# A change to a kernel

A Trainium2 kernel in raw Bass. Each change is traced through the code before it is run; then its result is given, and at the end why.

## The inputs

From the reference program:

~~~python
kernel_name = 'mk_recurrent_d2_jaxref_r8_3048f7'
~~~

The reference program's inputs, by name, type and shape:

~~~text
L0_attn_x: float32 [16, 512, 128]
L0_attn_w_in: float32 [256, 128]
L0_attn_b_in: float32 [256]
L0_attn_w_a: float32 [128, 1, 32]
L0_attn_b_a: float32 [128]
L0_attn_w_b: float32 [128, 1, 32]
L0_attn_b_b: float32 [128]
L0_attn_w_out: float32 [128, 256]
L0_attn_b_out: float32 [128]
L0_ffn_wqkv: float32 [2, 128, 1536]
L0_ffn_q_scale: float32 [2, 64]
L0_ffn_k_scale: float32 [2, 64]
L0_ffn_wo: float32 [2, 512, 128]
L0_ffn_ln_g: float32 [2, 128]
L0_ffn_ln_b: float32 [2, 128]
L0_ffn_w1: float32 [2, 128, 682]
L0_ffn_b1: float32 [2, 682]
L0_ffn_w2: float32 [2, 341, 128]
L0_ffn_b2: float32 [2, 128]
L1_attn_Wq: float32 [128, 128]
L1_attn_bq: float32 [128]
L1_attn_Wk: float32 [128, 128]
L1_attn_bk: float32 [128]
L1_attn_Wv: float32 [128, 128]
L1_attn_bv: float32 [128]
L1_attn_Wo: float32 [128, 128]
L1_attn_bo: float32 [128]
L1_ffn_gamma_x: float32 [128]
L1_ffn_gamma_slot: float32 [128]
L1_ffn_slot_embeds: float32 [8, 64, 128]
L1_ffn_w1: float32 [128, 512]
L1_ffn_w2: float32 [512, 128]
~~~

## The kernel

This version passes the check below. Parts that the changes do not touch are left out, as marked.

~~~python
import math
from contextlib import ExitStack
import numpy as np
import concourse.bass as bass
from concourse import mybir
F32 = mybir.dt.float32
BF16 = mybir.dt.bfloat16
I32 = mybir.dt.int32
ALU = mybir.AluOpType
ACT = mybir.ActivationFunctionType
AX = mybir.AxisListType.X
NB = 16
T = 512
NT = 4
C = 128
# ... lines 16 to 18 left out
class Queue:
# ... lines 20 to 22 left out
    def put(self, fn, waits=(), inc=None, step=1):
# ... lines 24 to 37 left out
    def emit(self, engine):
        for need, fn, inc, step in self.items:
# ... lines 40 to 44 left out
            if inc is not None:
                ins.then_inc(inc.handle, step)
class Program:
    def __init__(self, nc, ctx):
        self.nc, self.ctx = nc, ctx
        self.pe, self.dve, self.act, self.pool, self.sp = (Queue() for _ in range(5))
        self.ps = ctx.enter_context(nc.psum_tensor("ps", [128, 8, 512], F32))
        self.psb = self.ps[:, :, :].bitcast(BF16)
        self.free = [[] for _ in range(8)]
        self.names = 0
    def sem(self, name):
        return Sem(self.ctx.enter_context(self.nc.semaphore(name)))
    def sb(self, name, shape, dt=F32):
        return self.ctx.enter_context(self.nc.sbuf_tensor(name, shape, dt))
    def phase(self, name):
        self.P, self.V, self.A, self.G = (self.sem(f"{e}_{name}") for e in ("pe", "dve", "act", "pool"))
        self.name = name
    def mm(self, fn, *waits, inc=False):
        return self.pe.put(fn, waits, self.P if inc else None)
    def v(self, fn, *waits):
        return self.dve.put(fn, waits, self.V)
    def a(self, fn, *waits):
        return self.act.put(fn, waits, self.A)
    def g(self, fn, *waits):
        return self.pool.put(fn, waits, self.G)
    def dma(self, queue, sem, out, in_, *waits):
        return queue.put(lambda e: e.dma_start(out, in_), waits, sem, 16)
    def matmul(self, out, lhsT, rhs, *waits, start=True, stop=True, inc=False, skip=False):
        return self.mm(lambda e: e.matmul(out, lhsT, rhs, start=start, stop=stop, skip_group_check=skip),
                       *waits, inc=inc)
    def flip(self, out, in_, ident, *waits, inc=False):
        return self.mm(lambda e: e.transpose(out, in_, ident), *waits, inc=inc)
    def join(self, sems):
        for q in (self.pe, self.dve, self.act, self.pool, self.sp):
            q.put(None, [(s, s.count) for s in sems if s.count])
    def rsqrt_steps(self, y, v, s, *waits):
# ... lines 81 to 86 left out
        last = list(waits)
        def step(fn):
            last[:] = [self.v(fn, *last)]
            return last[0]
        return [lambda fn=fn: step(fn) for fn in fns]
    def rsqrt(self, y, v, s, *waits):
        for step in self.rsqrt_steps(y, v, s, *waits):
            t = step()
        return t
def bc(ap, *dims):
    for axis, count in dims:
        ap = ap.unsqueeze(axis)
        shape = list(ap.shape)
        shape[axis] = count
        ap = ap.to_broadcast(shape)
    return ap
def normalise(p, src, dst, st, mv, vt, rs, tmp, *waits, src_waits=()):
    last = None
    for c in range(NT):
        last = p.v(lambda e, c=c: e.bn_stats(st[:, c, :], src(c)), *waits, *src_waits)
    for c in range(NT):
        agg = p.v(lambda e, c=c: e.bn_aggr(mv[:, c, :], st[:, c, :]), last)
    t = p.v(lambda e: e.tensor_scalar(vt[:, :], mv[:, :, 1], 1e-5, None, ALU.add), agg)
    t = p.rsqrt(rs[:, :], vt[:, :], tmp[:, :], t)
    for c in range(NT):
        done = p.v(lambda e, c=c: e.tensor_scalar(dst(c), src(c), mv[:, c, 0:1], rs[:, c:c + 1],
                                                  ALU.subtract, ALU.mult), t)
    return done
def tiles(ap):
    return ap.rearrange("p (c t) -> p c t", c=NT)
def phase_norm(p, x, ident, ident_in, R, Z, winT, bin_b, weights_in):
    p.phase("norm")
    load = [p.sem(f"x_in{i}") for i in range(3)]
    with ExitStack() as c2:
        def sb(name, shape, dt=F32):
            return c2.enter_context(p.nc.sbuf_tensor(name, shape, dt))
        xin = sb("a_xin", [128, 3, NT, C])
        xn = sb("a_xn", [128, 2, NT, C])
        XS = sb("a_xs", [128, 2, T])
        st, mv = sb("a_st", [128, NT, 6]), sb("a_mv", [128, NT, 2])
        vt, rs, tmp = sb("a_vt", [128, NT]), sb("a_rs", [128, NT]), sb("a_tmp", [128, NT])
        zero = p.v(lambda e: e.memset(R[64:128, :, 0:1], 0.0))
        normed, turned, copied, proj, spread, zdone = {}, {}, {}, {}, {}, {}
        def norm(b):
            i = b % 3
            got = p.dma(p.sp, load[i], xin[:, i, :, :], x[b].rearrange("(c p) h -> p c h", p=128),
                        normed.get(b - 3))
            normed[b] = normalise(p, lambda c: xin[:, i, c, :], lambda c: xn[:, b % 2, c, :],
                                  st, mv, vt, rs, tmp, got, turned.get(b - 2))
        def turn(b):
            k = b % 2
            for c in range(NT):
                turned[b] = p.flip(p.ps[:, k, c * 128:(c + 1) * 128], xn[:, k, c, :], ident,
                                   normed[b], ident_in, *p.free[k], inc=(c == NT - 1))
            copied[b] = p.a(lambda e: e.copy(tiles(XS[:, k, :]), tiles(p.ps[:, k, :])[:, :, ::-1]), turned[b],
                            proj.get(b - 2), spread.get(b - 2))
            p.free[k] = [copied[b]]
        def project(b):
# ... lines 145 to 153 left out
            for j in range(2):
                bank = 2 + 2 * k + j
                at = b * NT + 2 * j
# ... lines 157 to 169 left out
def phase_conv(p, taps, Z, bias_b, weights_in):
    p.phase("conv")
    S = 3
    main_in = [p.sem(f"conv_w{i}") for i in range(S)]
    tail_in = [p.sem(f"conv_t{i}") for i in range(S)]
    L = taps.shape[1]
    with ExitStack() as c2:
        def sb(name, shape, dt=F32):
            return c2.enter_context(p.nc.sbuf_tensor(name, shape, dt))
        W = sb("c_w", [128, S, 2, 8, 128])
        W2 = sb("c_w2", [32, S, 2, 8, 32])
        CA = sb("c_ca", [128, 2, 2, 8, 64])
        SG = sb("c_sg", [128, 2, 2, 8, 64])
        used, summed, gated = {}, {}, {}
        for g in range(16):
            i, k = g % S, g % 2
            banks = (2 * (g % 4), 2 * (g % 4) + 1)
            for side in range(2):
                h0 = 128 * side + 8 * g
                src = bass.AP(taps.tensor, h0 * L, [[1, 128], [L, 8], [1, 128]])
                got = p.dma(p.sp, main_in[i], W[:, i, side, :, :], src, used.get(g - S))
# ... lines 191 to 204 left out
            bias = bc(bias_b[:, :].rearrange("p (s h) -> p s h", s=2)[:, :, 8 * g:8 * g + 8], (3, 64))
# ... lines 206 to 214 left out
def phase_mix(p, Z, ident, woutT, bout, S1D, weights_in):
    p.phase("mix")
    so = [p.sem(f"mix_o{i}") for i in range(2)]
    with ExitStack() as c2:
        GT = c2.enter_context(p.nc.sbuf_tensor("m_gt", [128, 2, 2, T], F32))
        S1 = c2.enter_context(p.nc.sbuf_tensor("m_s1", [128, 2, T], F32))
        copied, done, stored = {}, {}, {}
        def turn(b):
            k = b % 2
            for s in range(2):
                bank = 2 * k + s
                for c in range(NT):
                    t = p.flip(p.ps[:, bank, c * 128:(c + 1) * 128],
                               Z[:, 128 * s:128 * s + 128, b * NT + c], ident,
                               *p.free[bank], inc=(c == NT - 1))
            copied[b] = p.a(lambda e: e.copy(GT[:, k], p.ps[:, 2 * k:2 * k + 2, :]), t, done.get(b - 2))
            p.free[2 * k] = p.free[2 * k + 1] = [copied[b]]
# ... lines 232 to 248 left out
def phase_local(p, layer, R, ident, identb, masks, trig, qk_in, wqkv_in, wo_in, weights_in):
# ... lines 250 to 252 left out
    vs_in = [p.sem(f"loc{layer}_vs{i}") for i in range(2)]
    w_sem = p.sem(f"loc{layer}_w")
    with ExitStack() as c2:
        def sb(name, shape, dt=F32):
            return c2.enter_context(p.nc.sbuf_tensor(f"{name}_{layer}", shape, dt))
# ... lines 258 to 261 left out
        QS = sb("l_qs", [128, 2, 64])
# ... lines 263 to 266 left out
        ss, inv, tmp = sb("l_ss", [128, 2, 16]), sb("l_inv", [128, 2, 16]), sb("l_tmp", [128, 16])
        QD = sb("l_qd", [128, 2, 4, NW, 128])
        KT = sb("l_kt", [128, 2, 4, 64 + T])
        VT = sb("l_vt", [128, 2, NT, T])
        VS = sb("l_vs", [128, 2, NT, T])
# ... lines 272 to 275 left out
        p.dma(p.sp, w_sem, WQ[:, :], wqkv_in)
        p.dma(p.sp, w_sem, WO[:, :, :], wo_in.rearrange("(k p) h -> p k h", p=128))
        p.dma(p.sp, w_sem, TC[:, :, :, :], trig[0])
        p.dma(p.sp, w_sem, TS[:, :, :, :], trig[1])
        for s in range(2):
            src = qk_in[s]
            w = p.dma(p.sp, w_sem, QS[:, s, :], bass.AP(src.tensor, src.offset, [[0, 128], [1, 64]]))
# ... lines 283 to 290 left out
        qk, made, squared, sums, inverted, swung, crossed, mixed, chain, lengths = ({} for _ in range(10))
        qput, kput, vput, vshift, qkt = {}, {}, {}, {}, {}
        scored, top, expd, scaled, inverse, turned, ptput, pvd, oput, added = ({} for _ in range(10))
# ... lines 294 to 301 left out
        def square(u):
            k = u % 2
            squared[u] = p.a(lambda e: e.activation(SQ[:, :], RAW[:, u % 3, :], ACT.Square), made[u], sums.get(u - 1))
# ... lines 305 to 368 left out
        def score(i):
# ... lines 370 to 380 left out
            top[i] = p.v(lambda e: e.tensor_reduce(
                nmx[:, k, :], p.ps[:, 4:6, :].rearrange("p a (w t) -> p (a w) t", t=128), AX, ALU.max,
                negate=True), scored[i], expd.get(i - 2))
        def exps(i, half):
            k = i % 2
            for w8 in range(4 * half, 4 * half + 4):
                expd[i] = p.a(lambda e, w8=w8: e.activation(
                    PM[:, k, w8, :], p.ps[:, 4 + w8 // 4, 128 * (w8 % 4):128 * (w8 % 4) + 128], ACT.Exp,
                    bias=nmx[:, k, w8:w8 + 1], accum_out=sm[:, k, w8:w8 + 1]), top[i], turned.get(i - 2))
            p.free[4 + half] = [expd[i]]
        def scale(i):
            k = i % 2
            inverse[i] = p.v(lambda e: e.reciprocal(rc[:, k, :], sm[:, k, :]), expd[i], scaled.get(i - 2))
            scaled[i] = p.g(lambda e: e.tensor_tensor(PM[:, k], PM[:, k], bc(rc[:, k, :], (2, 128)), ALU.mult),
                            inverse[i])
        def turn(i):
# ... lines 397 to 409 left out
        def gather(i):
            b, j = i // 4, i % 4
            s, k = b % 2, i % 2
            for half in range(2):
                bank = 6 + half
                for w_ in range(4):
                    w8 = 4 * half + w_
                    V = (VT if w8 % 2 else VS)[:, s, w8 // 2, 128 * j:128 * j + 128]
# ... lines 418 to 424 left out
        def add(b):
            s = b % 2
            for j in range(4):
                t = p.matmul(p.ps[:, 3, :], WO[:, j, :], OT[:, s, j, :], oput[4 * b + 3, 0],
                             oput[4 * b + 3, 1], *p.free[3], start=(j == 0), stop=(j == 3), inc=(j == 3))
            added[b] = t
            p.v(lambda e: e.tensor_tensor(R[0:64, b, 0:T], p.ps[0:64, 3, :], R[0:64, b, 0:T], ALU.add), t)
            r = p.v(lambda e: e.tensor_tensor(R[64:128, b, 1:T + 1], p.ps[64:128, 3, :],
                                              R[64:128, b, 1:T + 1], ALU.add), t)
            p.free[3] = [r]
        for i in range(-6, steps + 3):
            def at(d, fn, *args):
                if 0 <= i + d < steps:
                    fn(i + d, *args)
# ... lines 439 to 459 left out
    p.join([p.P, p.V, p.A, p.G, w_sem] + vs_in)
def phase_ffn(p, layer, R, ident, w1_in, w2_in, cols_in, weights_in):
    p.phase(f"ffn{layer}")
    w_sem = p.sem(f"ffn{layer}_w")
    M = [128, 128, 85]
    with ExitStack() as c2:
        def sb(name, shape, dt=F32):
            return c2.enter_context(p.nc.sbuf_tensor(f"{name}_{layer}", shape, dt))
        W1 = sb("f_w1", [128, 682])
        W2 = sb("f_w2", [128, 3, 128])
# ... lines 470 to 472 left out
        HT = sb("f_ht", [128, 2, T])
        GG = sb("f_gg", [128, 2, 3, T])
        HH = sb("f_hh", [128, 2, 3, T])
        st, mv = sb("f_st", [128, NT, 6]), sb("f_mv", [128, NT, 2])
        vt, rs, tmp = sb("f_vt", [128, NT]), sb("f_rs", [128, NT]), sb("f_tmp", [128, NT])
        lg_in, lb_in, b1_in, b2_in = cols_in
        p.dma(p.sp, w_sem, W1[:, :], w1_in)
        for col, src in ((lg, lg_in), (lb, lb_in), (b2, b2_in)):
            p.dma(p.sp, w_sem, col[:, :], src.rearrange("(p o) -> p o", o=1))
        for k, m in enumerate(M):
            p.dma(p.sp, w_sem, W2[0:m, k, :], w2_in[128 * k:128 * k + m, :])
            for s in range(2):
                at = 341 * s + 128 * k
                w = p.dma(p.sp, w_sem, b1[0:m, s, k:k + 1], b1_in[at:at + m].rearrange("(p o) -> p o", o=1))
        normed, flipped, put, gate, act_, hid, done = ({} for _ in range(7))
        def norm(b):
            k = b % 2
            for c in range(NT):
                t = p.flip(p.ps[:, 0, 128 * c:128 * c + 128], R[:, b, 128 * c:128 * c + 128], ident,
                           *p.free[0], inc=(c == NT - 1))
            normed[b] = normalise(p, lambda c: p.ps[:, 0, 128 * c:128 * c + 128], lambda c: HN[:, k, c, :],
                                  st, mv, vt, rs, tmp, t, flipped.get(b - 2))
            p.free[0] = [normed[b]]
        def back(b):
            k = b % 2
            for c in range(NT):
                flipped[b] = p.flip(p.ps[:, 0, 128 * c:128 * c + 128], HN[:, k, c, :], ident,
                                    normed[b], *p.free[0], inc=(c == NT - 1))
            put[b] = p.a(lambda e: e.activation(HT[:, k, :], p.ps[:, 0, :], ACT.Identity, bias=lb[:, 0:1],
                                                scale=lg[:, 0:1]), flipped[b], w, done.get(b - 2))
            p.free[0] = [put[b]]
        def up(b):
            k = b % 2
            for n, m in enumerate(M):
                t = p.matmul(p.ps[0:m, 2 + n, :], W1[:, 341 + 128 * n:341 + 128 * n + m], HT[:, k, :], put[b], w,
                             *p.free[2 + n], inc=True)
                gate[b, n] = p.a(lambda e, n=n, m=m: e.activation(
                    GG[0:m, k, n, :], p.ps[0:m, 2 + n, :], ACT.Gelu, bias=b1[0:m, 1, n:n + 1]), t, hid.get((b - 2, 2)))
                p.free[2 + n] = [gate[b, n]]
            for n, m in enumerate(M):
                t = p.matmul(p.ps[0:m, 5 + n, :], W1[:, 128 * n:128 * n + m], HT[:, k, :],
                             *p.free[5 + n], inc=True)
                hid[b, n] = p.v(lambda e, n=n, m=m: e.scalar_tensor_tensor(
                    HH[0:m, k, n, :], p.ps[0:m, 5 + n, :], b1[0:m, 0, n:n + 1], GG[0:m, k, n, :],
                    ALU.add, ALU.mult), t, gate[b, n], done.get(b - 2), w)
                p.free[5 + n] = [hid[b, n]]
        def down(b):
            k = b % 2
            for n, m in enumerate(M):
                done[b] = p.matmul(p.ps[:, 1, :], W2[0:m, n, :], HH[0:m, k, n, :], hid[b, n], *p.free[1],
                                   start=(n == 0), stop=(n == 2), inc=(n == 2))
            for r, o in ((slice(0, 64), 0), (slice(64, 128), 1)):
                t = p.v(lambda e, r=r, o=o: e.scalar_tensor_tensor(
                    R[r, b, o:T + o], p.ps[r, 1, :], b2[r, 0:1], R[r, b, o:T + o], ALU.add, ALU.add), done[b])
            p.free[1] = [t]
        norm(0)
        back(0)
        for b in range(NB):
            if b + 1 < NB:
                norm(b + 1)
            up(b)
            if b + 1 < NB:
# ... lines 535 to 714 stand in the diff
                                        W2[:, n, :], hput[b, n], *p.free[6], start=(n == 0), stop=(n == 3),
                                        inc=(n == 3))
# ... lines 717 to 723 stand in the diff
                                      PR[:, s, :], catA[b, s], prput[b], *p.free[7], start=(s == 0),
                                      stop=(s == 3), inc=(s == 3))
# ... lines 726 to 748 stand in the diff
    H, D, KR = 16, 8, 96
    w_sem = p.sem("full_w")
    qk_out = [p.sem(f"full_qo{i}") for i in range(2)]
    qk_back = [[p.sem(f"full_qb{k}{s}") for s in range(2)] for k in range(3)]
    mx_out = [p.sem(f"full_mo{i}") for i in range(2)]
    mx_back = [p.sem(f"full_mb{i}") for i in range(2)]
    one_in = p.sem("full_one")
    fin_in = [p.sem(f"full_fi{i}") for i in range(2)]
    fin_out = [p.sem(f"full_fo{i}") for i in range(2)]
    with ExitStack() as c2:
        def sb(name, shape, dt=F32):
            return c2.enter_context(p.nc.sbuf_tensor(name, shape, dt))
        WA = sb("h_wa", [128, 4, 128])
        WV = sb("h_wv", [128, 128])
# ... lines 763 to 768 left out
        QS = sb("h_qs", [KR, 3, H, T], BF16)
# ... lines 770 to 783 left out
        X1 = sb("h_x1", [128, 2, NT, C])
        G = sb("h_g", [128, 2, NT, C])
        F = sb("h_f", [128, NT, C])
        for i, (dst, src) in enumerate(((WA[:, :, :], wqk_in), (WV[:, :], wvT_in), (WO[:, :], woT_in),
                                        (cb[:, :], colb_in), (BV[:, :], bvB_in), (BO[:, :], boB_in),
                                        (RC[:, :, :], rope_c), (RT[:, :, :, :], rope_t))):
            w = p.dma(p.sp, w_sem, dst, src)
        z2 = p.g(lambda e: e.memset(VA[:, :, :], 0.0))
        zero = []
        for k in range(3):
            zk = p.v(lambda e, k=k: e.memset(KS[64:KR, k, :, :], 0.0))
            zq = p.g(lambda e, k=k: e.memset(QS[64:KR, k, :, :], 0.0), z2)
            one = p.dma(p.sp, one_in, KS[72:75, k, :, :].rearrange("p h t -> p (h t)"), ones_in, zk)
# ... lines 797 to 801 left out
        maxed, folded, done_out, loads, got, rested, vroped, summed = ({} for _ in range(8))
# ... lines 803 to 818 left out
        def other_parts(b, s):
# ... lines 820 to 827 left out
            for m in range(3):
                for a in range(3):
                    row = 24 * m + 8 * a
                    src = QKD[k, s, m if s == 0 else a].rearrange("(h i) t -> i h t", i=8)
                    last = p.dma(p.sp, qk_back[k][s], dst[row:row + 8, k, :, :], src, split[b, s], *before, *zero[k])
            if s == 0:
                last = p.dma(p.sp, qk_back[k][0], QS[72:75, k, :, :].rearrange("p h t -> p (h t)"), none_in,
# ... lines 835 to 850 left out
        def rope(src, *waits):
            waits += (done_out.get("m4"),)
            for n, (par, tab) in enumerate(((0, 0), (1, 1), (0, 1), (1, 0))):
                t = p.g(lambda e, n=n, par=par, tab=tab: e.tensor_tensor(
                    m4[:, n], src[:, :, :, par::2], bc(RT[:, :, tab, :], (2, H)), ALU.mult), *waits)
            return t
        def maximum(b, u):
# ... lines 858 to 860 left out
            maxed[b] = p.v(lambda e: e.tensor_reduce(mx[:, b % 2, u:u + 1], p.ps[:, bank, :], AX, ALU.max,
                                                     negate=True), sreads[b], folded.get(b - 2))
# ... lines 863 to 878 left out
        def weigh(b, key, n, j):
            k, q, kt, s = b % 3, key // 2, 2 * (key % 2) + n, key % 2
            h, bank = 4 * q + j, 3 + (8 * key + 4 * n + j) % 3
            treads[b] = p.matmul(p.ps[:, bank, :], KS[0:KR, k, h, 128 * kt:128 * kt + 128], QS[0:KR, k, h, :],
                                 folded["in", b], *p.free[bank], inc=True)
            exp_done[b, key, n, j] = p.a(lambda e: e.activation(
                PT[:, s, j, n, :], p.ps[:, bank, :], ACT.Exp, scale=1.0 / math.sqrt(8.0)), treads[b],
                pv_done.get(("k", 8 * b + key - 2)))
            p.free[bank] = [exp_done[b, key, n, j]]
# ... lines 888 to 898 left out
        def divide(b, q):
# ... lines 900 to 936 left out
            t = done_out["add", b] = p.g(lambda e: e.tensor_tensor(X1[:, k], G[:, k], X1[:, k], ALU.add), t)
            done_out["out", b] = p.dma(p.sp, fin_out[k], out[b].rearrange("(c p) h -> p c h", p=128), X1[:, k], t)
        def fetch(b):
            k = b % 2
            p.dma(p.sp, fin_in[k], X1[:, k], X1D[b].rearrange("(c p) h -> p c h", p=128),
                  done_out.get(("out", b - 2)))
            got[b] = p.dma(p.sp, fin_in[k], G[:, k], GD[b].rearrange("(c p) h -> p c h", p=128),
                           done_out.get(("add", b - 2)))
        def gate(b):
            k = b % 2
            t = p.a(lambda e: e.activation(F[:, :], G[:, k], ACT.Tanh), got[b], done_out.get("gated"))
            loads[b] = done_out["gated"] = p.v(lambda e: e.scalar_tensor_tensor(
                G[:, k].rearrange("p c h -> p (c h)"), F[:, :].rearrange("p c h -> p (c h)"), 1.0,
                G[:, k].rearrange("p c h -> p (c h)"), ALU.add, ALU.mult), t)
# ... lines 951 to 955 left out
        def steps_of(b, s, at):
            return [(at[0], lambda: heads(b, s, 0)), (at[1], lambda: heads(b, s, 1)),
                    (at[2], lambda: first_part(b, s)), (at[3], lambda: other_parts(b, s))]
        def aside(b):
            todo = []
            if b + 2 < NB:
                todo += steps_of(b + 2, 0, (2, 5, 8, 11)) + steps_of(b + 2, 1, (22, 28, 31, 34))
            if b + 1 < NB:
                todo += [(36, lambda: values(b + 1)), (50, lambda: fold(b + 1))]
            if b < NB:
                todo += [(20, lambda: fetch(b)), (46, lambda: gate(b))]
                todo += [(at, lambda q=q: divide(b, q)) for q, at in enumerate((26, 42, 58))]
            if b:
                todo += [(10, lambda: divide(b - 1, 3)), (13, lambda: unturn(b - 1)),
# ... lines 970 to 978 left out
        for u in range(80):
            for at, fn in todo:
                if at == u:
                    fn()
            top(0, u)
        for b in range(NB + 1):
            todo = aside(b)
            for slot in range(64 if b < NB else 24):
                key, n, j = slot // 8, slot // 4 % 2, slot % 4
                for at, fn in todo:
                    if at == slot:
                        fn()
                if b < NB:
                    weigh(b, key, n, j)
                    top(b + 1, slot + 16)
                if j == 3 and (b < NB or key == 0) and 8 * b + key:
                    g = 8 * b + key - 1
                    apply(g // 8, g % 8, n)
    p.sp.put(None, [done_out["out", NB - 2], done_out["out", NB - 1]])
def program(nc, x, w_in, b_in, taps, bab, w_out, b_out, wqkv, q_scale, k_scale, wo, ln_g, ln_b, w1, b1, w2, b2,
            wqk, bqk, wvT, bv, woT, bo, gamma_x, gamma_slot, slots, e_w1, e_w2,
            ident, identb, masks, trig, rope_t, rope_c, ones, none, out):
    with ExitStack() as ctx:
        p = Program(nc, ctx)
        R = p.sb("R", [128, NB, T + 1])
        I, IB = p.sb("ident_s", [128, 128]), p.sb("identb_s", [128, 128], BF16)
        MK = p.sb("masks_s", [128, 2, 512], BF16)
        GX, GS = p.sb("gx_s", [128, 128]), p.sb("gs_s", [128, 128])
        w0, w1s = p.sem("const"), p.sem("const_rest")
        def row(ap, n):
            return bass.AP(ap.tensor, ap.offset, [[0, 128], [1, n]])
        def col(ap):
# ... lines 1011 to 1017 stand in the diff
        ready = p.dma(p.sp, w0, I[:, :], ident)
        with ExitStack() as c2:
            def sb(name, shape):
                return c2.enter_context(nc.sbuf_tensor(name, shape, F32))
            Z = sb("Z", [128, 256, 64])
            WI, BI, BAB = sb("win_s", [128, 256]), sb("bin_s", [128, 256]), sb("bab_s", [128, 256])
            WO, BO = sb("wout_s", [128, 2, 128]), sb("bout_s", [128, 1])
            p.dma(p.act, w1s, WI[:, :], w_in)
            p.dma(p.act, w1s, BI[:, :], row(b_in, 256))
            p.dma(p.act, w1s, BAB[:, :], row(bab, 256))
            p.dma(p.act, w1s, WO[:, :, :], w_out.rearrange("(s p) h -> p s h", p=128))
            p.dma(p.act, w1s, BO[:, :], col(b_out))
            p.dma(p.act, w1s, IB[:, :], identb)
            p.dma(p.act, w1s, MK[:, :, :], masks)
            p.dma(p.act, w1s, GX[:, :], row(gamma_x, 128))
            params = p.dma(p.act, w1s, GS[:, :], row(gamma_slot, 128))
            phase_norm(p, x, I[:, :], ready, R, Z, WI, BI, params)
            phase_conv(p, taps, Z, BAB, params)
            phase_mix(p, Z, I[:, :], WO, BO, S1D, params)
        for layer in range(2):
            phase_local(p, layer, R, I[:, :], IB[:, :], MK, trig, (q_scale[layer], k_scale[layer]),
                        wqkv[layer], wo[layer], params)
            phase_ffn(p, layer, R, I[:, :], w1[layer], w2[layer],
                      (ln_g[layer], ln_b[layer], b1[layer], b2[layer]), params)
        p.phase("gamma")
        for g in (GX, GS):
# ... lines 1044 to 1051 stand in the diff
        block = ctx.enter_context(nc.Block())
        block.sync(p.sp.emit)
        block.tensor(p.pe.emit)
        block.vector(p.dve.emit)
        block.scalar(p.act.emit)
        block.gpsimd(p.pool.emit)
def constants():
    n, d, window = 512, 64, 64
    f = np.float32
    half = np.arange(0, d, 2, dtype=f)
    inv = (f(1.0) / f(10000.0) ** (half / f(d))).astype(f)
    t = np.arange(n, dtype=f)
    freqs = t[:, None] * inv[None, :]
    freqs = np.concatenate([freqs, freqs], -1)
    base = (half + f(0.4 * d)) / f(1.4 * d)
    power = (t - n // 2) / f(window // 2)
    scale = (base[None, :] ** power[:, None]).astype(f)
    scale = np.concatenate([scale, scale], -1)
    cos, sin = np.cos(freqs).astype(f), np.sin(freqs).astype(f)
    sin = sin * np.concatenate([-np.ones(32, f), np.ones(32, f)])
    trig = np.stack([np.stack([cos * scale * f(8), cos / scale]), np.stack([sin * scale * f(8), sin / scale])])
# ... lines 1073 to 1076 left out
    first = np.where(keep & (k >= 64), f(0), f(-1e30))
    masks = np.stack([np.concatenate([first] + [rest] * 3, 1), np.concatenate([rest] * 4, 1)], 1)
# ... lines 1079 to 1084 left out
    return {
        "ident": np.eye(128, dtype=f),
# ... lines 1087 to 1095 left out
def kernel(**inputs):
# ... lines 1097 to 1120 left out
    fed, args = {}, {}
    for name, v in arrays.items():
        v = np.ascontiguousarray(v)
        fed[f"in_{name}"] = v
        args[name] = nc.dram_tensor(f"in_{name}", v.shape, mybir.dt.from_np(v.dtype), kind="ExternalInput").ap()
    args["out"] = nc.dram_tensor("out_0", (16, 512, 128), F32, kind="ExternalOutput").ap()
# ... lines 1127 to 1129 left out
~~~

## The check

Each version is built for the chip and then run in the instruction-level simulator with its race detector on. The run must end, and the outputs must be finite and agree with the reference within bounds. A version can fail by a data race, a semaphore race, a deadlock, NaN or inf, wrong values, a read of memory that it has not written, or a refusal by the build. The simulator fills memory that was never written with NaN and refuses most reads of bytes that still belong to an earlier tile.

## Change 1, to the kernel above

~~~diff
--- before.py
+++ after.py
@@ -535,180 +535,161 @@
                 back(b + 1)
             down(b)
     p.join([p.P, p.V, p.A, w_sem])
-def phase_gate(p, x, R, S1D, ident, gammaB, X1D, XRD, XT2, weights_in):
-    p.phase("gate")
-    sl = [p.sem(f"gate_s{i}") for i in range(2)]
-    xl = [p.sem(f"gate_x{i}") for i in range(2)]
-    so = [p.sem(f"gate_o{i}") for i in range(2)]
-    so2 = [p.sem(f"gate_r{i}") for i in range(2)]
+def phase_experts(p, x, R, S1D, ident, gammaB, X1D, XT2, slots_in, gslotB, w1_in, w2_in, GD, weights_in):
+    p.phase("experts")
+    w_sem = p.sem("ex_w")
+    xl = [p.sem(f"ex_x{i}") for i in range(2)]
+    x1o = [p.sem(f"ex_o{i}") for i in range(2)]
+    go = [p.sem(f"ex_g{i}") for i in range(2)]
     with ExitStack() as c2:
         def sb(name, shape, dt=F32):
             return c2.enter_context(p.nc.sbuf_tensor(name, shape, dt))
-        SI = sb("g_si", [128, 2, T])
-        SL = sb("g_sl", [128, 2, T])
-        XI = sb("g_xi", [128, 2, NT, C])
-        X1 = sb("g_x1", [128, 2, NT, C])
-        XN = sb("g_xn", [128, 2, NT, C])
-        XR = sb("g_xr", [128, 2, NT, C])
-        JK = sb("g_jk", [128, 4, C])
-        ns, ri = sb("g_ns", [128, NT]), sb("g_ri", [128, NT])
+        SI, SL = sb("g_si", [128, 2, T]), sb("g_sl", [128, 2, T])
+        XI, X1, XN = (sb(f"g_{n}", [128, 2, NT, C]) for n in ("xi", "x1", "xn"))
+        JG = sb("g_jk", [128, 4, C])
+        gns, gri = sb("g_ns", [128, NT]), sb("g_ri", [128, NT])
         st, mv = sb("g_st", [128, NT, 6]), sb("g_mv", [128, NT, 2])
         vt, rs, tmp = sb("g_vt", [128, NT]), sb("g_rs", [128, NT]), sb("g_tmp", [128, NT])
-        silu, prod, flipped, summed, normed, turned, scaled, sq = ({} for _ in range(8))
-        st1, st2, loaded = {}, {}, {}
-        def first(b):
-            k = b % 2
-            loaded[b] = p.dma(p.sp, xl[k], XI[:, k], x[b].rearrange("(c p) h -> p c h", p=128), summed.get(b - 2))
-            got = p.dma(p.sp, sl[k], SL[:, k, :], S1D[b], prod.get(b - 2))
-            for r, o in ((slice(0, 64), 0), (slice(64, 128), 1)):
-                silu[b] = p.a(lambda e, r=r, o=o: e.activation(SI[r, k, :], R[r, b, o:T + o], ACT.Silu),
-                              flipped.get(b - 2))
-            prod[b] = p.v(lambda e: e.tensor_tensor(SI[:, k, :], SI[:, k, :], SL[:, k, :], ALU.mult), silu[b], got)
-            for c in range(NT):
-                flipped[b] = p.flip(p.ps[:, k, 128 * c:128 * c + 128], SI[:, k, 128 * c:128 * c + 128], ident,
-                                    prod[b], *p.free[k], inc=(c == NT - 1))
-        def second(b):
-            k = b % 2
-            summed[b] = p.v(lambda e: e.tensor_tensor(X1[:, k], p.ps[:, k, :].rearrange("p (c h) -> p c h", c=NT),
-                                                      XI[:, k], ALU.add), flipped[b], loaded[b], st1.get(b - 2))
-            p.free[k] = [summed[b]]
-            st1[b] = p.dma(p.sp, so[k], X1D[b].rearrange("(c p) h -> p c h", p=128), X1[:, k], summed[b])
-            normed[b] = normalise(p, lambda c: X1[:, k, c, :], lambda c: XN[:, k, c, :], st, mv, vt, rs, tmp,
-                                  summed[b], turned.get(b - 2), scaled.get(b - 2))
-            for c in range(NT):
-                sq[b] = p.a(lambda e, c=c: e.activation(JK[:, c, :], XN[:, k, c, :], ACT.Square,
-                                                        accum_out=ns[:, c:c + 1]), normed[b], scaled.get(b - 1))
-            for c in range(NT):
-                turned[b] = p.flip(p.ps[:, 2 + k, 128 * c:128 * c + 128], XN[:, k, c, :], ident, normed[b],
-                                   *p.free[2 + k], inc=(c == NT - 1))
-            t = p.a(lambda e: e.copy(XT2[:, b, :], p.ps[:, 2 + k, :]), turned[b])
-            p.free[2 + k] = [t]
-        def third(b):
-            k = b % 2
-            t = p.v(lambda e: e.tensor_scalar(vt[:, :], ns[:, :], 1e-24, None, ALU.max), sq[b])
-            t = p.rsqrt(ri[:, :], vt[:, :], tmp[:, :], t)
-            for c in range(NT):
-                scaled[b] = p.v(lambda e, c=c: e.scalar_tensor_tensor(
-                    XR[:, k, c, :], XN[:, k, c, :], ri[:, c:c + 1], gammaB[:, :], ALU.mult, ALU.mult),
-                    t, weights_in, st2.get(b - 2))
-            st2[b] = p.dma(p.sp, so2[k], XRD[b].rearrange("(c p) h -> p c h", p=128), XR[:, k], scaled[b])
-        first(0)
-        for b in range(NB):
-            if b + 1 < NB:
-                first(b + 1)
-            second(b)
-            third(b)
-    p.join([p.P, p.V, p.A] + so + so2)
-def phase_moe(p, XRD, SED, gslotB, w1_in, w2_in, GD, ident, weights_in):
-    p.phase("moe")
-    w_sem = p.sem("moe_w")
-    xl = [p.sem(f"moe_x{i}") for i in range(2)]
-    so = [p.sem(f"moe_o{i}") for i in range(2)]
-    with ExitStack() as c2:
-        def sb(name, shape, dt=F32):
-            return c2.enter_context(p.nc.sbuf_tensor(name, shape, dt))
-        W1 = sb("e_w1", [128, 512])
-        W2 = sb("e_w2", [128, 4, 128])
-        SE = sb("e_se", [128, 4, 128])
-        ST = sb("e_st", [128, 512])
-        JK = sb("e_jk", [128, 4, C])
-        ns, ri, tm = sb("e_ns", [128, 4]), sb("e_ri", [128, 4]), sb("e_tm", [128, 4])
-        XR = sb("e_xr", [128, 2, NT, C])
+        W1, W2 = sb("e_w1", [128, 512]), sb("e_w2", [128, 4, 128])
+        SE, ST = sb("e_se", [128, 4, 128]), sb("e_st", [128, 512])
+        XR = sb("e_xr", [128, 3, NT, C])
         XRT = sb("e_xrt", [128, 2, T])
-        EA = sb("e_ea", [128, 4, 512])
-        EB = sb("e_eb", [128, 4, 512])
-        EAT = sb("e_eat", [128, 4, 512])
-        EBT = sb("e_ebt", [128, 4, 512])
+        EA = sb("e_ea", [128, 2, 4, 512])
+        EB = sb("e_eb", [128, 2, 4, 512])
+        EAT, EBT = sb("e_eat", [128, 4, 512]), sb("e_ebt", [128, 4, 512])
         mA, mB, sA, sB, rA, rB = (sb(f"e_{n}", [128, 2, 4]) for n in ("ma", "mb", "sa", "sb", "ra", "rb"))
         SLT = sb("e_slt", [128, 512])
         HT = sb("e_ht", [128, 4, 512])
         PR = sb("e_pr", [128, 4, 128])
         GO = sb("e_go", [128, 2, NT, C])
-        p.dma(p.sp, w_sem, W1[:, :], w1_in)
-        p.dma(p.sp, w_sem, W2[:, :, :], w2_in.rearrange("(k p) h -> p k h", p=128))
-        w = p.dma(p.sp, w_sem, SE[:, :, :], SED.rearrange("(k p) h -> p k h", p=128))
+        p.dma(p.act, w_sem, W1[:, :], w1_in)
+        p.dma(p.act, w_sem, W2[:, :, :], w2_in.rearrange("(k p) h -> p k h", p=128))
+        w = p.dma(p.act, w_sem, SE[:, :, :], slots_in.rearrange("(k p) h -> p k h", p=128))
         for c in range(4):
-            t = p.a(lambda e, c=c: e.activation(JK[:, c, :], SE[:, c, :], ACT.Square, accum_out=ns[:, c:c + 1]), w)
-        t = p.v(lambda e: e.tensor_scalar(ns[:, :], ns[:, :], 1e-24, None, ALU.max), t)
-        t = p.rsqrt(ri[:, :], ns[:, :], tm[:, :], t)
+            t = p.a(lambda e, c=c: e.activation(JG[:, c, :], SE[:, c, :], ACT.Square, accum_out=gns[:, c:c + 1]), w)
+        t = p.v(lambda e: e.tensor_scalar(gns[:, :], gns[:, :], 1e-24, None, ALU.max), t)
+        t = p.rsqrt(gri[:, :], gns[:, :], tmp[:, :], t)
         for c in range(4):
-            u = p.v(lambda e, c=c: e.scalar_tensor_tensor(SE[:, c, :], SE[:, c, :], ri[:, c:c + 1], gslotB[:, :],
-                                                          ALU.mult, ALU.mult), t, weights_in)
+            t2 = p.v(lambda e, c=c: e.scalar_tensor_tensor(SE[:, c, :], SE[:, c, :], gri[:, c:c + 1], gslotB[:, :],
+                                                           ALU.mult, ALU.mult), t, weights_in)
         for c in range(4):
-            t = p.flip(p.ps[:, 0, 128 * c:128 * c + 128], SE[:, c, :], ident, u, inc=(c == 3))
-        st_ready = p.a(lambda e: e.copy(ST[:, :], p.ps[:, 0, :]), t)
-        p.free[0] = [st_ready]
-        loaded, turned, putx, eA, eB, nB, slots, hput, prput, out, gput, stored = ({} for _ in range(12))
-        logA, logB, fA, fB, catA, catB, procd = ({} for _ in range(7))
-        def fetch(b):
-            k = b % 2
-            loaded[b] = p.dma(p.sp, xl[k], XR[:, k], XRD[b].rearrange("(c p) h -> p c h", p=128), slots.get(b - 2))
+            t = p.flip(p.ps[:, 7, 128 * c:128 * c + 128], SE[:, c, :], ident, t2, inc=(c == 3))
+        st_ready = p.a(lambda e: e.copy(ST[:, :], p.ps[:, 7, :]), t)
+        p.free[7] = [st_ready]
+        got, silu, prod, flipped, summed, x1_out, stats, inv, normed = ({} for _ in range(9))
+        turned, sq, inv2, scaled, chain = ({} for _ in range(5))
+        def load(g):
+            k = g % 2
+            p.dma(p.sp, xl[k], XI[:, k], x[g].rearrange("(c p) h -> p c h", p=128), summed.get(g - 2))
+            got[g] = p.dma(p.sp, xl[k], SL[:, k, :], S1D[g], prod.get(g - 2))
+        def gate(g):
+            k = g % 2
+            for r, o in ((slice(0, 64), 0), (slice(64, 128), 1)):
+                silu[g] = p.a(lambda e, r=r, o=o: e.activation(SI[r, k, :], R[r, g, o:T + o], ACT.Silu),
+                              flipped.get(g - 2))
+            prod[g] = p.g(lambda e: e.tensor_tensor(SI[:, k, :], SI[:, k, :], SL[:, k, :], ALU.mult), silu[g], got[g])
+        def add(g):
+            k = g % 2
+            for c in range(NT):
+                flipped[g] = p.flip(p.ps[:, 0, 128 * c:128 * c + 128], SI[:, k, 128 * c:128 * c + 128], ident,
+                                    prod[g], *p.free[0], inc=(c == NT - 1))
+            summed[g] = p.v(lambda e: e.tensor_tensor(X1[:, k], p.ps[:, 0, :].rearrange("p (c h) -> p c h", c=NT),
+                                                      XI[:, k], ALU.add), flipped[g], got[g], x1_out.get(g - 2))
+            p.free[0] = [summed[g]]
+            x1_out[g] = p.dma(p.sp, x1o[k], X1D[g].rearrange("(c p) h -> p c h", p=128), X1[:, k], summed[g])
+        def stat(g):
+            k = g % 2
+            for c in range(NT):
+                t = p.v(lambda e, c=c: e.bn_stats(st[:, c, :], X1[:, k, c, :]), summed[g])
+            for c in range(NT):
+                t2 = p.v(lambda e, c=c: e.bn_aggr(mv[:, c, :], st[:, c, :]), t)
+            t = p.v(lambda e: e.tensor_scalar(vt[:, :], mv[:, :, 1], 1e-5, None, ALU.add), t2)
+            chain[g] = p.rsqrt_steps(rs[:, :], vt[:, :], tmp[:, :], t)
+        def root(g, table, first, last):
+            for step in chain[g][first:last]:
+                table[g] = step()
+        def norm(g):
+            k = g % 2
+            for c in range(NT):
+                normed[g] = p.v(lambda e, c=c: e.tensor_scalar(XN[:, k, c, :], X1[:, k, c, :], mv[:, c, 0:1],
+                                                               rs[:, c:c + 1], ALU.subtract, ALU.mult),
+                                inv[g], turned.get(g - 2), sq.get(g - 2))
+        def square(g):
+            k = g % 2
+            for c in range(NT):
+                sq[g] = p.a(lambda e, c=c: e.activation(JG[:, c, :], XN[:, k, c, :], ACT.Square,
+                                                        accum_out=gns[:, c:c + 1]), normed[g], inv2.get(g - 1))
+        def turn(g):
+            k = g % 2
+            for c in range(NT):
+                turned[g] = p.flip(p.ps[:, 0, 128 * c:128 * c + 128], XN[:, k, c, :], ident, normed[g],
+                                   *p.free[0], inc=(c == NT - 1))
+            t = p.a(lambda e: e.copy(XT2[:, g, :], p.ps[:, 0, :]), turned[g])
+            p.free[0] = [t]
+        def length(g):
+            t = p.v(lambda e: e.tensor_scalar(gns[:, :], gns[:, :], 1e-24, None, ALU.max), sq[g])
+            chain[g] = p.rsqrt_steps(gri[:, :], gns[:, :], tmp[:, :], t)
+        def scale(g):
+            k = g % 2
+            for c in range(NT):
+                scaled[g] = p.v(lambda e, c=c: e.scalar_tensor_tensor(
+                    XR[:, g % 3, c, :], XN[:, k, c, :], gri[:, c:c + 1], gammaB[:, :], ALU.mult, ALU.mult),
+                    inv2[g], weights_in, slots.get(g - 3))
+        putx, logs, eA, eB, nB, fA, fB, catA, catB, slots = ({} for _ in range(10))
+        slput, hput, procd, prput, out, gput, stored, ra = ({} for _ in range(8))
+        used = [0]
         def flipx(b):
             k = b % 2
             for c in range(NT):
-                t = p.flip(p.ps[:, 0, 128 * c:128 * c + 128], XR[:, k, c, :], ident, loaded[b], *p.free[0],
+                t = p.flip(p.ps[:, 0, 128 * c:128 * c + 128], XR[:, b % 3, c, :], ident, scaled[b], *p.free[0],
                            inc=(c == NT - 1))
-            putx[b] = p.a(lambda e: e.copy(XRT[:, k, :], p.ps[:, 0, :]), t, logA.get((b - 2, 3)))
+            putx[b] = p.a(lambda e: e.copy(XRT[:, k, :], p.ps[:, 0, :]), t, logs.get(("A", b - 2, 3)))
             p.free[0] = [putx[b]]
-        def logits(b):
-            k = b % 2
+        def score(b, kind, n):
+            k = b % 2
+            bank = 1 + used[0] % 3
+            used[0] += 1
+            tile = slice(128 * n, 128 * n + 128)
+            if kind == "B":
+                lhs, rhs, E, m, s, e_, f = ST[:, tile], XRT[:, k, :], EB, mB, sB, eB, fB
+            else:
+                lhs, rhs, E, m, s, e_, f = XRT[:, k, tile], ST[:, :], EA, mA, sA, eA, fA
+            logs[kind, b, n] = p.matmul(p.ps[:, bank, :], lhs, rhs, st_ready, putx[b], *p.free[bank], inc=True)
+            t = p.v(lambda e: e.tensor_reduce(m[:, k, n:n + 1], p.ps[:, bank, :], AX, ALU.max, negate=True),
+                    logs[kind, b, n], e_.get((b - 2, n)))
+            e_[b, n] = p.a(lambda e: e.activation(E[:, k, n, :], p.ps[:, bank, :], ACT.Exp, bias=m[:, k, n:n + 1],
+                                                  accum_out=s[:, k, n:n + 1]),
+                           t, f.get(b - 2), nB.get(b - 2), ra.get(b - 2))
+            p.free[bank] = [e_[b, n]]
+        def divide(b):
+            k = b % 2
+            t = p.v(lambda e: e.reciprocal(rB[:, k, :], sB[:, k, :]), eB[b, 3], nB.get(b - 2))
+            nB[b] = p.g(lambda e: e.tensor_tensor(EB[:, k], EB[:, k], bc(rB[:, k, :], (2, 512)), ALU.mult), t)
+        def across(b, kind, c):
+            k, bank = b % 2, 4 + c % 2
+            E, f = (EB, fB) if kind == "B" else (EA, fA)
             for n in range(4):
-                bank = 1 + n % 3
-                logB[b, n] = p.matmul(p.ps[:, bank, :], ST[:, 128 * n:128 * n + 128], XRT[:, k, :],
-                                      st_ready, putx[b], *p.free[bank], inc=True)
-                t = p.v(lambda e, n=n, bank=bank: e.tensor_reduce(mB[:, k, n:n + 1], p.ps[:, bank, :], AX, ALU.max,
-                                                                  negate=True), logB[b, n])
-                eB[b, n] = p.a(lambda e, n=n, bank=bank: e.activation(
-                    EB[:, n, :], p.ps[:, bank, :], ACT.Exp, bias=mB[:, k, n:n + 1], accum_out=sB[:, k, n:n + 1]),
-                    t, fB.get(b - 1))
-                p.free[bank] = [eB[b, n]]
-            for n in range(4):
-                bank = 1 + (n + 1) % 3
-                logA[b, n] = p.matmul(p.ps[:, bank, :], XRT[:, k, 128 * n:128 * n + 128], ST[:, :],
-                                      *p.free[bank], inc=True)
-                t = p.v(lambda e, n=n, bank=bank: e.tensor_reduce(mA[:, k, n:n + 1], p.ps[:, bank, :], AX, ALU.max,
-                                                                  negate=True), logA[b, n])
-                eA[b, n] = p.a(lambda e, n=n, bank=bank: e.activation(
-                    EA[:, n, :], p.ps[:, bank, :], ACT.Exp, bias=mA[:, k, n:n + 1], accum_out=sA[:, k, n:n + 1]),
-                    t, fA.get(b - 1))
-                p.free[bank] = [eA[b, n]]
-        def weigh(b):
-            k = b % 2
-            t = p.v(lambda e: e.reciprocal(rB[:, k, :], sB[:, k, :]), eB[b, 3])
-            for n in range(4):
-                nB[b, n] = p.v(lambda e, n=n: e.tensor_scalar(EB[:, n, :], EB[:, n, :], rB[:, k, n:n + 1], None,
-                                                              ALU.mult), t)
-            for c in range(4):
-                bank = 4 + c % 2
-                for n in range(4):
-                    fB[b] = p.flip(p.ps[:, bank, 128 * n:128 * n + 128], EB[:, n, 128 * c:128 * c + 128], ident,
-                                   nB[b, 3], *p.free[bank], inc=(n == 3))
-                catB[b, c] = p.a(lambda e, c=c, bank=bank: e.copy(EBT[:, c, :], p.ps[:, bank, :]), fB[b],
-                                 slots.get(b - 1))
-                p.free[bank] = [catB[b, c]]
+                t = p.flip(p.ps[:, bank, 128 * n:128 * n + 128], E[:, k, n, 128 * c:128 * c + 128], ident,
+                           nB[b] if kind == "B" else eA[b, 3], *p.free[bank], inc=(n == 3))
+            f[b] = t
+            if kind == "B":
+                t = catB[b, c] = p.a(lambda e: e.copy(EBT[:, c, :], p.ps[:, bank, :]), t, slots.get(b - 1))
+            else:
+                t = catA[b, c] = p.v(lambda e: e.tensor_copy(EAT[:, c, :], p.ps[:, bank, :]), t, out.get(b - 1))
+            p.free[bank] = [t]
+        def slot_sums(b):
             for n in range(NT):
-                slots[b] = p.matmul(p.ps[:, 6, :], XR[:, k, n, :], EBT[:, n, :], catB[b, n], loaded[b],
+                slots[b] = p.matmul(p.ps[:, 6, :], XR[:, b % 3, n, :], EBT[:, n, :], catB[b, n],
                                     *p.free[6], start=(n == 0), stop=(n == 3), inc=(n == 3))
-            slput = p.v(lambda e: e.tensor_copy(SLT[:, :], p.ps[:, 6, :]), slots[b], hput.get((b - 1, 3)))
-            p.free[6] = [slput]
-            for c in range(4):
-                bank = 4 + c % 2
-                for n in range(4):
-                    fA[b] = p.flip(p.ps[:, bank, 128 * n:128 * n + 128], EA[:, n, 128 * c:128 * c + 128], ident,
-                                   eA[b, 3], *p.free[bank], inc=(n == 3))
-                catA[b, c] = p.v(lambda e, c=c, bank=bank: e.tensor_copy(EAT[:, c, :], p.ps[:, bank, :]), fA[b],
-                                 out.get(b - 1))
-                p.free[bank] = [catA[b, c]]
-            return slput
-        def expert(b, slput):
-            k = b % 2
-            for n in range(4):
-                bank = 6 + n % 2
-                t = p.matmul(p.ps[:, bank, :], W1[:, 128 * n:128 * n + 128], SLT[:, :], slput, w, *p.free[bank],
-                             inc=True)
-                hput[b, n] = p.a(lambda e, n=n, bank=bank: e.activation(HT[:, n, :], p.ps[:, bank, :], ACT.Gelu),
-                                 t, procd.get(b - 1))
-                p.free[bank] = [hput[b, n]]
+            slput[b] = p.v(lambda e: e.tensor_copy(SLT[:, :], p.ps[:, 6, :]), slots[b], hput.get((b - 1, 3)))
+            p.free[6] = [slput[b]]
+        def up(b, n):
+            bank = 6 + n % 2
+            t = p.matmul(p.ps[:, bank, :], W1[:, 128 * n:128 * n + 128], SLT[:, :], slput[b], w, *p.free[bank],
+                         inc=True)
+            hput[b, n] = p.a(lambda e: e.activation(HT[:, n, :], p.ps[:, bank, :], ACT.Gelu), t, procd.get(b - 1))
+            p.free[bank] = [hput[b, n]]
+        def down(b):
             for s in range(4):
                 for n in range(4):
                     procd[b] = p.matmul(p.ps[:, 6, 128 * s:128 * s + 128], HT[:, n, 128 * s:128 * s + 128],
@@ -717,7 +698,9 @@
             prput[b] = p.v(lambda e: e.tensor_copy(PR[:, :, :], p.ps[:, 6, :].rearrange("p (s h) -> p s h", s=4)),
                            procd[b], out.get(b - 1))
             p.free[6] = [prput[b]]
-            ra = p.v(lambda e: e.reciprocal(rA[:, k, :], sA[:, k, :]), eA[b, 3])
+        def combine(b):
+            k = b % 2
+            ra[b] = p.v(lambda e: e.reciprocal(rA[:, k, :], sA[:, k, :]), eA[b, 3])
             for c in range(NT):
                 for s in range(4):
                     out[b] = p.matmul(p.ps[:, 7, 128 * c:128 * c + 128], EAT[:, s, 128 * c:128 * c + 128],
@@ -726,23 +709,57 @@
             for c in range(NT):
                 gput[b] = p.v(lambda e, c=c: e.tensor_scalar(
                     GO[:, k, c, :], p.ps[:, 7, 128 * c:128 * c + 128], rA[:, k, c:c + 1], 0.5, ALU.mult, ALU.mult),
-                    out[b], ra, stored.get(b - 2))
+                    out[b], ra[b], stored.get(b - 2))
             p.free[7] = [gput[b]]
-            stored[b] = p.dma(p.sp, so[k], GD[b].rearrange("(c p) h -> p c h", p=128), GO[:, k], gput[b])
-        fetch(0)
-        flipx(0)
-        fetch(1)
-        logits(0)
-        for b in range(NB):
-            if b + 1 < NB:
-                flipx(b + 1)
-            slput = weigh(b)
-            if b + 2 < NB:
-                fetch(b + 2)
-            if b + 1 < NB:
-                logits(b + 1)
-            expert(b, slput)
-    p.join([p.P, p.V, p.A, w_sem] + so)
+            stored[b] = p.dma(p.sp, go[k], GD[b].rearrange("(c p) h -> p c h", p=128), GO[:, k], gput[b])
+        for b in range(-4, NB):
+            def at(d, fn, *args):
+                if 0 <= b + d < NB:
+                    fn(b + d, *args)
+            if b == -4:
+                load(0)
+            at(5, load)
+            at(0, across, "B", 0)
+            at(3, add)
+            at(0, across, "B", 1)
+            at(1, score, "B", 0)
+            at(3, stat)
+            at(0, across, "B", 2)
+            at(3, root, inv, 0, 3)
+            at(0, across, "B", 3)
+            at(3, root, inv, 3, 6)
+            at(1, score, "B", 1)
+            at(3, root, inv, 6, 9)
+            at(0, slot_sums)
+            at(3, root, inv, 9, 11)
+            at(1, score, "B", 2)
+            at(3, norm)
+            at(0, across, "A", 0)
+            at(1, score, "B", 3)
+            at(3, square)
+            at(1, divide)
+            at(0, up, 0)
+            at(0, across, "A", 1)
+            at(0, up, 1)
+            at(3, turn)
+            at(0, across, "A", 2)
+            at(0, up, 2)
+            at(0, across, "A", 3)
+            at(3, length)
+            at(0, up, 3)
+            at(4, gate)
+            at(1, score, "A", 0)
+            at(3, root, inv2, 0, 4)
+            at(0, down)
+            at(1, score, "A", 1)
+            at(3, root, inv2, 4, 8)
+            at(1, score, "A", 2)
+            at(3, root, inv2, 8, 11)
+            at(0, combine)
+            at(1, score, "A", 3)
+            at(3, scale)
+            at(2, flipx)
+    p.join([p.P, p.V, p.A, p.G, w_sem] + x1o + go)
 def phase_full(p, XT2, X1D, GD, QKD, MXD, ident, wqk_in, ones_in, none_in, wvT_in, woT_in, colb_in, bvB_in, boB_in,
                rope_c, rope_t, out, weights_in):
     p.phase("full")
@@ -1011,7 +1028,6 @@
             return ap.rearrange("(p o) -> p o", o=1)
         S1D = nc.dram_tensor("s1_scratch", (NB, 128, T), F32, kind="Internal").ap()
         X1D = nc.dram_tensor("x1_scratch", (NB, T, C), F32, kind="Internal").ap()
-        XRD = nc.dram_tensor("xr_scratch", (NB, T, C), F32, kind="Internal").ap()
         GD = nc.dram_tensor("g_scratch", (NB, T, C), F32, kind="Internal").ap()
         QKD = nc.dram_tensor("qk_scratch", (3, 2, 3, 128, T), BF16, kind="Internal").ap()
         MXD = nc.dram_tensor("mx_scratch", (2, 3, 64, 128), BF16, kind="Internal").ap()
@@ -1044,8 +1060,7 @@
             p.v(lambda e, g=g: e.tensor_scalar(g[:, :], g[:, :], math.sqrt(128.0), None, ALU.mult), params)
         gammas = (p.V, p.V.count)
         XT2 = R[:, :, 0:T]
-        phase_gate(p, x, R, S1D, I[:, :], GX, X1D, XRD, XT2, gammas)
-        phase_moe(p, XRD, slots, GS, e_w1, e_w2, GD, I[:, :], gammas)
+        phase_experts(p, x, R, S1D, I[:, :], GX, X1D, XT2, slots, GS, e_w1, e_w2, GD, gammas)
         phase_full(p, XT2, X1D, GD, QKD, MXD, I[:, :], wqk, ones, none, wvT, woT, bqk, row(bv, 128),
                    row(bo, 128), rope_c.rearrange("s p t -> p s t"),
                    rope_t.rearrange("(c p) s d -> p c s d", p=128), out, params)
~~~

### Trace

1. The diff, hunk by hunk.
- Hunk 1 removes `phase_gate` and the first half of `phase_moe`, and adds `phase_experts` with semaphores `ex_w`, `xl`, `x1o`, `go`. `XI`, `X1`, `XN`, `SI`, `SL`, `EA`, `EB` get two slots and `XR` three. Banks: 0 for add/turn/flipx, 1 to 3 for score, 4 and 5 for across, 6 and 7 for the expert.
- Hunk 2 splits `combine` from `down`; bank 7, `rA`, `ra[b]`.
- Hunk 3 replaces the old loop with a schedule over `range(-4, NB)` through `at`.
- Hunk 4 removes the DRAM tensor `XRD`.
- Hunk 5 calls `phase_experts` instead of the two phases.

2. Names and order of definition. `XRD` loses its writer and its reader together. `slots` is a dict made before any inner call of `scale`, and the DRAM input is now named `slots_in`, so the two do not clash. `divide(0)` runs in trip -1 and `across(0, ...)` in trip 0, so `nB[0]` exists. `root` covers steps 0:3, 3:6, 6:9, 9:11 for `inv` and 0:4, 4:8, 8:11 for `inv2`; both ranges end at 11. The length of the list sits in left-out lines; if it is 11, all are consumed.

3. Operand legality. The two new Pool operations, `prod` on `SI`/`SL` and `nB` on `EB`/`rB`, are F32 multiplies that touch SBUF only, and the Trainium skill bars GpSimd from PSUM. The ScalarE and VectorE reads of `p.ps` are in F32. One output of 512 fp32 fills one bank. Nothing here would be refused.

4. Preamble. `gns` and `JG` are written by ScalarE, then VectorE takes the `max` of `gns` and 1e-24 in place, and `square(0)` writes `gns` again. Is that write ordered after the preamble reads? `square(0)` waits on `normed[0]`, a VectorE increment later in that queue than every preamble VectorE operation, and `st_ready` is earlier on ScalarE. This place holds.

5. Loads against their users, first trips. The lines are:
`p.dma(p.sp, xl[k], XI[:, k], x[g]..., summed.get(g - 2))` and
`got[g] = p.dma(p.sp, xl[k], SL[:, k, :], S1D[g], prod.get(g - 2))`.
The dicts are read when the Python call is made, so a wait exists only if the key was stored by then.
- Trip -4: `load(0)`, then `at(5, load)` gives `load(1)`; later `at(4, gate)` gives `gate(0)`, storing `prod[0]`.
- Trip -3: `at(5, load)` gives `load(2)`. It asks for `summed.get(0)` and `prod.get(0)`. The second is stored. The first is set only inside `add(0)`, which is `at(3, add)` in this same trip -3, two lines further down.
So `summed.get(0)` is None. `None` waits already occur in the passing code for first trips (`normed.get(b - 3)`), so the call simply carries no wait.

6. Does another wait on the SP queue supply the order? Before `load(2)` the queue holds the two DMAs of `load(0)` and the two of `load(1)`, all with no wait from this phase. The first `x1_out` DMA, which waits on `summed[0]`, is put by `add(0)` after `load(2)`. The `SL` half of `load(2)` waits on `prod[0]`, yet it follows the `XI` half. So the `XI[:, 0]` write of batch 2 is issued right after `load(1)`.

7. What it meets. `XI[:, 0]` is written by `load(0)` and read by `add(0)`: `X1[:, k], p.ps[:, 0, :]..., XI[:, k], ALU.add`, waiting on `flipped[0]`, `got[0]`. Neither wait orders the batch 2 write. The batch 0 and batch 2 writes are two DMAs on one queue; the Trainium skill says that DMAs through the same engine may finish out of order and that only the completion semaphore orders them. So there is a write against a write, and a write against the VectorE read, with nothing between.

8. Middle and last trips. In trip b, `load(b + 5)` asks for `summed[b + 3]`, while `add(b + 3)` comes later in trip b. In trip 4: `load(9)` into slot 1, while `add(7)` still has to read slot 1. The queue then holds `x1_out[6]`, which waits on `summed[6]`, one batch too early. In trip 10, `load(15)` asks for `summed[13]`, also not stored. The wait is therefore absent for every g.

9. The same fault on the semaphore. `xl[0]` reaches 32 for `got[0]` from the two DMAs of `load(0)`, but the `XI` half of `load(2)` adds 16 more with no order after that wait. So 32 could be met with part of `SL` batch 0 missing. This is a semaphore race as a second face of step 7; the overlapping write is issued before any such wait needs to pass.

10. `SL` by the same test: `prod[g - 2]` is stored in trip g-6, and `load(g)` runs in trip g-5. The half that fills `SL` is guarded.

11. Remaining places. `XR[:, g % 3]`: `scale(g)` in trip g-3 waits on `slots[g - 3]`, stored earlier in that trip by `slot_sums`, and `flipx(g - 3)` is earlier on TensorE. `X1[:, k]` waits on `x1_out[g - 2]`, and `summed[g]` waits on `flipped[g]`, which is later on TensorE than `turn(g - 2)`, whose flips waited on `normed[g - 2]`. `XT2` aliases `R`: `turn(g)` copies into `R[:, g, 0:T]` in trip g-3, after both `silu` reads in trip g-4: the copy waits on `turned[g]`, which is later on TensorE than the flips of `add(g)` that waited on `prod[g]`, and `prod[g]` waited on `silu[g]`. Bank 0 passes from `add` to `turn` to `flipx` through `p.free[0]`. `EB` is overwritten after `f.get(b - 2)`, two trips behind and stored. No second fault was met.

12. Weighing. Each `load(g)` with g of 2 or more lacks the wait on the reader of `XI`, on every schedule, and the overlapping DMA is queued directly behind the one still writing that slot. A race detector should report the unordered accesses to `XI[:, 0]` first; the shared count on `xl[0]` is the rival, met later at a wait. The forecast is a data race.

Verdict before the run: it fails with a data race (chance of passing: 5 in 100).

### Result

The version failed with a data race.

~~~text
RaceCondition: Single-core race (core 0)
WRITE(g_xi) without proper synchronization with prior op WRITE(g_xi) that updates ex_x0 to 16, but this WRITE only waited on ex_x0 >= 0. Both are SDMA packets (numbered per (queue, engine) ring, over the whole run, in the order their producers registered them): prior is packets on HWDGE queue of SP (qSPDynamicHW) engines 0,1,2,3,4,5,6,7,8,9,10,11,12,13,14,15 (#199 on engine 0); current is packets on HWDGE queue of SP (qSPDynamicHW) engines 0,1,2,3,4,5,6,7,8,9,10,11,12,13,14,15 (#203 on engine 0): same ring (engine 0), but no packet from #199 up to (not including) #203 carries DMB or WB, and a  [cut]
Prior Instruction I-387 :  SP DMACopy wait:S[ffn1_w]>=208 out=[dt.float32@g_xi_set:[[1024, 128], [128, 4], [1, 128]]] in=[dt.float32@in_x_set:[[128, 128], [16384, 4], [1, 128]]] queue=qSPDynamicHW mode=Copy oob_is_err=True cce_op=AluOpType.bypass single_packet=False ant_dge_precooked=True  update:S[ex_x0]+=16
Current Instruction I-391 :  SP DMACopy out=[dt.float32@g_xi_set:[[1024, 128], [128, 4], [1, 128]]] in=[dt.float32@in_x_set+131072:[[128, 128], [16384, 4], [1, 128]]] queue=qSPDynamicHW mode=Copy oob_is_err=True cce_op=AluOpType.bypass single_packet=False ant_dge_precooked=True  update:S[ex_x0]+=16
~~~

## Trying a fix

Steps 5 to 7 found this fault: I-387 is the `XI` half of `load(0)`, I-391 that of `load(2)`. I-391 waited on `ex_x0` >= 0 because `summed.get(0)` was None. `load` must run after `add` stores that key; the message is cut.

~~~diff
--- before.py
+++ after.py
@@ -719,7 +719,7 @@
             if b == -4:
                 load(0)
-            at(5, load)
             at(0, across, "B", 0)
             at(3, add)
+            at(5, load)
             at(0, across, "B", 1)
             at(1, score, "B", 0)
~~~

In trip g-5 `add(g - 2)` now stores `summed[g - 2]` before `load(g)` reads it. That wait follows `got[g - 2]` and, through `flipped`, `prod[g - 2]`, so the slot and the count on `xl` are both guarded. `gate(g)` still finds `got[g]` a trip later, and every wait names an earlier put, so no deadlock is expected. The remaining risk lies in left-out lines, such as the step count of `rsqrt_steps`, and in a fault hidden so far. Chance of passing: 88 in 100.

The patched version passed the check.

The run confirms that the new place of `at(5, load)` removes the reported race, and the check met no second fault; the patched version was not run on a chip. The try's "a trip later" holds for g of 1 or more: `load(0)` and `gate(0)` are both built in trip -4, `load(0)` first. The patch cures the fault: `load(g)` now waits on the reader of its `XI` slot. It gives up the unsafe overlap of the `XI` half with `add(g - 2)`. The `SL` half needs only `prod[g - 2]`, but it is queued behind the `XI` half and so is now held until `summed[g - 2]` too. The rest of the change is kept.

## Why change 1 failed

The deciding rule is on the DMA page of the Trainium skill: two DMAs on one queue are not ordered in their writes, and only the full completion semaphore says that data has landed.

Before the change, `first(b + 1)` was built in trip b. It asked for `summed[b - 1]`, which `second(b - 1)` had stored a trip earlier.

A chip could be harmed: batch 2 may overwrite `XI[:, 0]` before or while `add(0)` reads it (not run).

The trace in hindsight. Steps 5 to 7 decided it.

Step 12 is false in "queued directly behind the one still writing that slot". Three DMAs stand between: the `SL` half of `load(0)` and both halves of `load(1)`, as step 6 had it.

Step 11 is false in "two trips behind": `score(b, ...)` runs in trip b - 1 and `f[b - 2]` is stored in trip b - 2, so the key is two batches but only one trip behind. It is stored all the same.

Step 2 left the length of the `rsqrt_steps` list open; the patched version uses the same splits, and the check accepts them.

The shared count on `xl[0]` of step 9 was not reported. The patched version lacks that fault, since `load(2)` there waits on `summed[0]`, which comes after the waits on `got[0]` in both `gate(0)` and `add(0)`. The VectorE read of step 7 is unordered in the failing version too, though the message names only the writes.

To carry over. When a software-pipelined schedule takes its waits from dicts filled as the queue is built, check for each `.get(g - n)` whose order is needed that the call storing that key comes earlier in build order, including within the same trip. A None is harmless where there is no earlier use, as in the first trips, or where other waits already give the order.
